# A change to a kernel

A Trainium2 kernel in raw Bass. Each change is traced through the code before it is run; then its result is given, and at the end why.

## The inputs

The reference program's inputs, by name, type and shape:

~~~text
x: float32 [3125, 256]
src: int32 [53125]
dst: int32 [53125]
edge_attr_3: float32 [53125, 3]
L0_gnn_W: float32 [256, 256]
L0_gnn_a_src: float32 [8, 32]
L0_gnn_a_dst: float32 [8, 32]
L0_gnn_edge_W: float32 [256, 3]
L0_gnn_edge_b: float32 [256]
L0_gnn_bias: float32 [256]
L1_gnn_W1l: float32 [256, 256]
L1_gnn_b1l: float32 [256]
L1_gnn_W1r: float32 [256, 256]
L1_gnn_W2l: float32 [256, 256]
L1_gnn_b2l: float32 [256]
L1_gnn_W2r: float32 [256, 256]
L1_gnn_W3l: float32 [256, 256]
L1_gnn_b3l: float32 [256]
L1_gnn_W3r: float32 [256, 256]
L2_gnn_W: float32 [256, 256]
L2_gnn_b: float32 [256]
L3_gnn_W0: float32 [256, 256]
L3_gnn_al0: float32 [4, 64]
L3_gnn_ar0: float32 [4, 64]
L3_gnn_b0: float32 [256]
L3_gnn_W1: float32 [256, 256]
L3_gnn_al1: float32 [4, 64]
L3_gnn_ar1: float32 [4, 64]
L3_gnn_b1: float32 [256]
~~~

## The kernel

This version passes the check below. Parts that the changes do not touch are left out, as marked.

~~~python
import concourse.bass as bass
from concourse import mybir
from contextlib import ExitStack
F32 = mybir.dt.float32
I32 = mybir.dt.int32
BF16 = mybir.dt.bfloat16
F16 = mybir.dt.float16
ALU = mybir.AluOpType
ACT = mybir.ActivationFunctionType
AX = mybir.AxisListType
N, E, D = 3125, 53125, 256
P = 128
FC = D // P
# ... lines 14 to 16 left out
NPAD = -(-N // (5 * P)) * 5 * P
CW = 4 * P
CHUNKS = [(0, P)] + [(lo, CW) for lo in range(P, NPAD, CW)]
NCH = len(CHUNKS)
ROW_OF = [lo // P for lo, _ in CHUNKS]
ROWS = NPAD // P
# ... lines 23 to 27 left out
NG = TILES // T
SLOTS = T + 1
LINKS = T + 2
LAYERS = [("gat_edge", 8, D + 16), ("sum", 0, D), ("sum", 0, D), ("sum", 0, D), ("sum", 0, D),
          ("gat", 4, D + 8), ("gat", 4, D + 8)]
NL = len(LAYERS)
ATT = [l for l in range(NL) if LAYERS[l][0] != "sum"]
LN_STAGES = [0, 3, 4, 6]
ROOT_STAGES = [0, 1, 2, 3]
MEAN_LAYERS = [1, 2, 3]
DEN_STAGES = [0, 3, 5, 6]
FROM_ACT_STAGES = [3, 4, 5, 6]
# ... lines 40 to 86 left out
def gnn_program(nc, a, out, stop):
    last_stage = NL - 1 if stop is None else stop
    ctx = ExitStack()
    with ctx:
        def sb(name, shape, dt=F32):
            return ctx.enter_context(nc.sbuf_tensor(name, shape, dt))
        def sem(name):
            return ctx.enter_context(nc.semaphore(name))
        xT = sb("xT", [P, FC, NPAD])
# ... lines 96 to 100 left out
        std = sb("std", [P, 2, 8])
        floor = sb("floor", [P, 9])
        norm = sb("norm", [P, NPAD])
        w_table = [sb(f"w_table{s}", [P, FC, TW if s in (0, 5, 6) else D]) for s in range(NL)]
        w_roots = sb("w_roots", [P, 3 * FC * D + 8])
        w_root = {s: w_roots[:, (s - 1) * FC * D:s * FC * D].rearrange("p (f d) -> p f d", f=FC) for s in (1, 2, 3)}
        bias = sb("bias", [P, 7, FC])
        w_enc = sb("w_enc", [4 * PARTS * PARTS, D], BF16)
        ident = sb("ident", [P, P])
# ... lines 110 to 116 stand in the diff
        head_of = {8: sb("head_of8", [8, FC, P]), 4: sb("head_of4", [4, FC, P])}
        head_col = {8: sb("head_col8", [P, FC, 8]), 4: sb("head_col4", [P, FC, 4])}
        src_idx = sb("src_idx", [P, TILES], I32)
        dst_idx = sb("dst_idx", [P, TILES], I32)
        base = sb("base", [P, NG], I32)
        last = sb("last", [1, NG], I32)
# ... lines 123 to 181 left out
        key_hot = [norm[:, k * KEYS // 2:(k + 1) * KEYS // 2].bitcast(F16) for k in range(KEY_BUFS - 1)]
# ... lines 183 to 204 left out
        resc_f = [sb(f"resc_f{p}", [P, FC + 1]) for p in range(2)]
        resc_h = [sb(f"resc_h{p}", [8, 1]) for p in range(2)]
        resc_by_f = [sb(f"resc_by_f{p}", [4, FC]) for p in range(2)]
        head_any = sb("head_any", [4, P])
        other_f = sb("other_f", [4, FC])
# ... lines 210 to 215 stand in the diff
        shift = small[:, 96:104].rearrange("p (b k) -> p b k", b=2)
        scaled_at = 4 * FC * CW + CW + 2 * 4 * D
        scaled = [rows[:, scaled_at + b * FC * CW:scaled_at + (b + 1) * FC * CW].rearrange("p (f n) -> p f n", f=FC) for b in range(2)]
        def tb(w, b):
            at = 4 * FC * CW + CW + b * 4 * w
            return rows[:, at:at + 4 * w].rearrange("p (k w) -> p k w", k=4)
# ... lines 222 to 227 left out
        ps = ctx.enter_context(nc.psum_tensor("ps", [P, 8, 512], F32))
# ... lines 229 to 240 left out
        near_ps = [ps[:, 3 * b:3 * b + 3, 0:4 * TQ].rearrange("p c (w q) -> p c w q", w=4) for b in range(2)]
        gat_resc_ps = ps[:, 0, 0:FC]
        gat_ex_ps = [ps[:, 1, b * 4 * T:(b + 1) * 4 * T].rearrange("p (t h) -> p t h", t=T) for b in range(2)]
        gat_max_ps = ps[0:32, 1, 128:256]
        gat_ps = [ps[:, 2 + b, 0:D] for b in range(2)]
# ... lines 246 to 252 stand in the diff
        scores = {l: nc.dram_tensor(f"scores{l}", (NPAD, 4 * PARTS), BF16, kind="Internal").ap() for l in (5, 6)}
        in_tiles = nc.dram_tensor("in_tiles", (NG, T * P), BF16, kind="Internal").ap()
        attr_parts = nc.dram_tensor("attr_parts", (4 * PARTS * PARTS, PAD_E), BF16, kind="Internal").ap()
        w_edge_parts = nc.dram_tensor("w_edge_parts", (PARTS, 4, D), BF16, kind="Internal").ap()
# ... lines 257 to 313 left out
        ex_ready = sem("ex_ready")
        resc_ready = sem("resc_ready")
        resc_copied = sem("resc_copied")
        dve_step = sem("dve_step")
# ... lines 318 to 329 stand in the diff
        st_ready = sem("st_ready")
        root_ready = sem("root_ready")
        root_held = sem("root_held")
        deg_held = sem("deg_held")
# ... lines 334 to 339 stand in the diff
        degree_inverse = sem("degree_inverse")
        row_ready = sem("row_ready")
        row_out = sem("row_out")
        stored = [sem("stored0"), sem("stored1")]
# ... lines 344 to 378 left out
            def then(self, ins):
                self.wait(self.done(ins))
# ... lines 381 to 403 left out
        def row_banks(i, s, last):
            nk = CHUNKS[i][1] // P
# ... lines 406 to 420 left out
        def layer_done(eng, l):
            if l in ATT:
                eng.wait_ge(added, NG * (ATT.index(l) + 1) + 1)
                eng.wait_ge(windows_done, NG * (ATT.index(l) + 1))
            else:
                eng.wait_ge(layer_added, l)
        def store_tables(sp, s):
            last = s == last_stage
            for i, (lo, n) in enumerate(CHUNKS):
                nk, b = n // P, (NCH * (s + 1) + i) % 2
                sp.wait_ge(row_out, ROWS * (s + 1) + lo // P + nk)
                w = D if last else LAYERS[s + 1][2]
                to = out if last else tables[s + 1]
                sp.dma_start(to[lo:lo + n, :].rearrange("(k p) w -> p k w", p=P), tb(w, b)[:, 0:nk, :]).then_inc(stored[b], 16)
                if not last and s + 1 in scores:
                    sp.wait_ge(split_ready, NCH * (s - 4) + i + 1)
                    sp.dma_start(scores[s + 1][lo:lo + n, :].rearrange("(k p) w -> p k w", p=P),
                                 split[:, b, 0:nk, :]).then_inc(stored[b], 16)
# ... lines 439 to 479 left out
        def edge_pe(pe, l, turns, sum_turns):
            mm = nc.tensor.matmul
            H = 8
            TH = T * H
            pe.wait_ge(row_out, ROWS * (l + 1))
            pe.wait_ge(tables_aside, TABLES_ASIDE)
            pe.wait_ge(aside, ASIDE + 16)
            def encode(m, j, h, q):
                par, turn = pair_of(j, h)
                if q == 0:
                    pe.wait_ge(attr_landed[par], 16 * (turn + 1))
# ... lines 491 to 496 left out
            def spread(m, j, h, q):
                par, turn = pair_of(j, h)
# ... lines 499 to 507 left out
            def turn_scores(n):
# ... lines 509 to 511 left out
                nc.tensor.transpose(alT_ps[0:TH, :], al3[:, 0:TH], ident[:, :]).then_inc(alT_ready, 1)
            def turn_back(n):
                wait_alone(pe, shift_ready, n + 1)
                nc.tensor.transpose(back_ps[:, 0:TH], shifted[0:TH, :], ident[0:TH, 0:TH]).then_inc(back_ready, 1)
            def rescales(n, b):
                wait_alone(pe, ex_ready, n + 1)
                mm(resc_ps[:, 0:FC], head_at8[:, :], resc8[b % 2][:, 0:FC], start=True, stop=True)
                mm(resc_ps[:, FC:FC + 1], head_sel8[:, :], resc8[b % 2][:, FC:FC + 1], start=True, stop=True).then_inc(resc_ready, 1)
# ... lines 520 to 588 left out
        def adjacency_pe(pe):
            mm = nc.tensor.matmul
            pe.wait_ge(row_out, ROWS)
# ... lines 592 to 613 left out
        def sum_pe(pe, l, turns, sum_turns):
            mm = nc.tensor.matmul
            pe.wait_ge(row_out, ROWS * (l + 1))
# ... lines 617 to 649 left out
        def gat_pe(pe, l, turns, sum_turns):
            mm = nc.tensor.matmul
# ... lines 652 to 654 left out
            pe.wait_ge(row_out, ROWS * (l + 1))
# ... lines 656 to 663 left out
            def turn_scores(n):
                wait_alone(pe, al_ready, ag + n + 1)
                nc.tensor.transpose(alT_ps[0:TH, :], al3[:, 0:TH], ident[:, :]).then_inc(alT_ready, 1)
            def turn_back(n):
                wait_alone(pe, shift_ready, ag + n + 1)
                nc.tensor.transpose(back_ps[:, 0:TH], shifted[0:TH, :], ident[0:TH, 0:TH]).then_inc(back_ready, 1)
            def rescales(n, par):
# ... lines 671 to 673 left out
                mm(gat_resc_ps, head_any[:, :], resc_by_f[par][:, :], start=True, stop=True).then_inc(resc_ready, 1)
# ... lines 675 to 716 left out
            for j in range(4):
                if j > 1:
                    pe.wait_ge(near_held, 4 * (l - 5) + j - 1)
                for w in range(4 * PARTS):
                    ins = mm(near_ps[j % 2][:, w // 4, w % 4, :], near_of_tile[:, j, :].rearrange("p (n w) -> p n w", w=4 * PARTS)[:, :, w],
# ... lines 722 to 732 left out
        def node_pe(pe, s):
            mm = nc.tensor.matmul
            cb, rb = NCH * (s + 1), ROWS * (s + 1)
            last = s == last_stage
            root = s in ROOT_STAGES and not last
            w = D if last else LAYERS[s + 1][2]
            if s >= 0:
                layer_done(pe, s)
            if s in LN_STAGES:
                lb = NCH * LN_STAGES.index(s)
            def source(i):
                lo, n = CHUNKS[i]
                if s in (1, 2):
                    return (u + t)[i % 4][:, :, 0:n]
                if s == 3 and not last:
                    return scaled[i % 2][:, :, 0:n]
                return (rT if s == 5 else xT)[:, :, lo:lo + n]
            def denominators(part):
                H = 9 if s == 0 else LAYERS[s][1]
                for k in DEN_PARTS[part]:
                    ins = nc.tensor.transpose(den_ps[part][:, k - DEN_PARTS[part][0], 0:H], den[0:H, k * P:(k + 1) * P], ident[0:H, 0:H])
                ins.then_inc(den_turned, 1)
            def factors(i):
# ... lines 756 to 761 stand in the diff
                    pe.wait_ge(from_act, NCH * FROM_ACT_STAGES.index(s) + i)
                elif i > 0:
                    pe.wait_ge(to_act, NCH * TO_ACT_STAGES.index(s) + i)
                if s == 3:
                    pe.wait_ge(degree_inverse, 1)
                    for k in range(n // P):
                        of_node = root_of_degree[:, lo // P + k:lo // P + k + 1].broadcast_to([P, P])
                        ins = mm(ps[:, 0, k * P:(k + 1) * P], of_node, ident[:, :], start=True, stop=True)
                else:
                    H = LAYERS[s][1]
                    pe.wait_ge(inv_rows, NCH * ATT.index(s) + i + 1)
                    for f in range(FC):
                        ins = mm(ps[:, f, 0:n], head_of[H][:, f, :], den[0:H, lo:lo + n], start=True, stop=True)
                ins.then_inc(den_bc, 1)
            def inverse_rows(i):
                H = LAYERS[s][1]
                pe.wait_ge(inv_ready, 2 * ATT.index(s) + (1 if i < 2 else 2))
                if i == NCH - 1:
                    pe.wait_ge(inv_rows, NCH * ATT.index(s) + 1)
# ... lines 781 to 817 stand in the diff
                if i > 0:
                    pe.wait_ge(root_held, NCH * ROOT_STAGES.index(s) + i)
                wr = w_root[s + 1] if s < 3 else w_table[4]
                x = source(i)
                for f in range(FC):
                    for k in range(FC):
                        ins = mm(ps[:, 4 + f, 0:n], wr[:, k, f * P:(f + 1) * P], x[:, k, :], start=k == 0, stop=k == 1)
                ins.then_inc(root_ready, 1)
            def table_rows(i):
                x = source(i)
                for b, held in row_banks(i, s, last):
                    if i > 0:
                        pe.wait_ge(row_out, rb + min(ROW_OF[i], ROW_OF[i - 1] + held[-1] + 1))
                    for k in held:
                        ins = table_row(x, k, ps[:, b, (k - held[0]) * D:(k - held[0]) * D + w])
                    ins.then_inc(row_ready, len(held))
            def table_row(x, k, into):
                if last:
                    for f in range(FC):
                        ins = nc.tensor.transpose(into[:, f * P:(f + 1) * P], x[:, f, k * P:(k + 1) * P], ident[:, :])
                else:
                    for f in range(FC):
                        ins = mm(into, x[:, f, k * P:(k + 1) * P], w_table[s + 1][:, f, 0:w],
# ... lines 841 to 848 left out
            if s in ATT:
                for i in range(2, NCH):
                    inverse_rows(i)
                pe.wait_ge(inv_rows, NCH * (ATT.index(s) + 1))
            if s == NL - 1:
                for x in range(NCH + 1):
                    factors(x + 1)
# ... lines 856 to 874 stand in the diff
                    if s >= 0:
                        pe.wait_ge(st_ready, NCH * s + i + 1)
                    else:
                        pe.wait_ge(x_loaded[i], 16)
                    if root:
                        roots(i)
                    table_rows(i)
        def edge_act(act, l):
            H = 8
            TH = T * H
            def hot(g, par, half):
# ... lines 886 to 892 left out
                for k in range(4 * half, 4 * half + 4):
                    ins = nc.scalar.activation(edge_hot[par][:, k, :], iota[:, 0:P], ACT.Abs, scale=-1.0,
                                               bias=local[:, bass.ds(g * T + k, 1)])
                if half == 1:
                    ins.then_inc(hot_step, 1)
                    act.wait_ge(hot_step, g + 1)
                    nc.scalar.activation(edge_hot[par], edge_hot[par], ACT.Relu, scale=-1.0, bias=unit[:, :]).then_inc(onehot_ready, 1)
            def encoded(m, q):
# ... lines 901 to 904 left out
                nc.scalar.activation(enc[:, q % 2, :, :].rearrange("p t (h d) -> p t h d", h=H)[:, :, :, 1:HEAD],
                                     enc_ps.rearrange("p t (h d) -> p t h d", h=H), ACT.Relu).then_inc(enc_copied, 1)
# ... lines 907 to 918 left out
            def rescales(n, b):
                act.wait_ge(resc_ready, n + 1)
                nc.scalar.activation(resc_f[b % 2][:, :], resc_ps, ACT.Copy).then_inc(resc_copied, 1)
            def node_sums_out(g, j):
# ... lines 923 to 925 left out
                nc.scalar.activation(edge_sums[:, j % 2, D:D + 9], edge_node_ps[j % 2][:, 0:9], ACT.Copy).then_inc(node_copied, 1)
# ... lines 927 to 959 left out
        def gat_act(act, l):
# ... lines 961 to 963 left out
            def hot(g, par):
                act.wait_ge(windows_done, ag + g - 1)
                for k in range(T):
                    ins = nc.scalar.activation(gat_hot[par][:, k, :], iota[:, 0:P], ACT.Abs, scale=-1.0,
                                               bias=local[:, bass.ds(g * T + k, 1)])
                ins.then_inc(hot_step, 1)
                act.wait_ge(hot_step, ag + g + 1)
                nc.scalar.activation(gat_hot[par], gat_hot[par], ACT.Relu, scale=-1.0, bias=unit[:, :]).then_inc(onehot_ready, 1)
# ... lines 972 to 979 left out
            def near_group(n, par):
                if not (isinstance(n, int) and n < 2):
                    act.wait_ge(er_ready, gl + n - 1)
                nc.scalar.activation(near[:, par, :, :], near_all[:, bass.ds(n * T, T), :], ACT.Copy).then_inc(near_copied, 1)
            def step(g, h, j):
# ... lines 985 to 991 left out
                nc.scalar.activation(gat_sums[:, j % 2, :], gat_node_ps[j % 2], ACT.Copy).then_inc(node_copied, 1)
            for j in range(4):
                act.wait_ge(near_turned, 4 * (l - 5) + j + 1)
                nc.scalar.activation(near_all.rearrange("p (q j) (c w) -> p j c w q", j=4, w=4)[:, j, :, :, :], near_ps[j % 2],
                                     ACT.Copy).then_inc(near_held, 1)
# ... lines 997 to 1003 left out
        def adjacency_act(act):
            def clear(c, columns):
                nc.scalar.activation(stage_words[c % 2][:, :, columns], unit[:, :].unsqueeze(2).broadcast_to([P, ROWS, columns.stop - columns.start]),
                                     ACT.Copy, scale=0.0).then_inc(stage_cleared, 1)
            act.wait_ge(tables_aside, TABLES_ASIDE)
            clear(0, slice(0, PITCH // 2))
            for j in range(PACKS):
# ... lines 1011 to 1018 left out
                for h, (lo, hi) in enumerate(HALVES):
                    nc.scalar.activation(adj_stage[c % 2][:, lo:hi, bass.ds(place_of, SPAN)],
                                         adj_ps[j % 4][:, h, 0:(hi - lo) * SPAN].rearrange("p (t n) -> p t n", n=SPAN),
                                         ACT.Copy).then_inc(adj_copied, 1)
                n = i - (CP - CLEARS)
                if n >= 0 and c + 1 < NCK:
                    if n == 0 and c == 0:
                        act.wait_ge(aside, ASIDE)
                    elif n == 0:
                        act.wait_ge(adj_stored[(c + 1) % 2], 16 * ((c + 1) // 2))
                    clear(c + 1, slice(n * CLEAR, min((n + 1) * CLEAR, PITCH // 2)))
        def node_act(act, s):
            cb, rb = NCH * (s + 1), ROWS * (s + 1)
            last = s == last_stage
            w = D if last else LAYERS[s + 1][2]
            if s in LN_STAGES:
# ... lines 1035 to 1048 stand in the diff
                nc.scalar.activation(std[:, i % 2, 0:nk].unsqueeze(2), moments[:, i % 2, 0:nk, 1:2], ACT.Sqrt,
                                     bias=eps[:, :]).then_inc(std_ready, 1)
            def normed_out(i):
                nk = CHUNKS[i][1] // P
# ... lines 1053 to 1059 stand in the diff
                if s not in FROM_ACT_STAGES or i >= NCH:
                    return
                lo, n = CHUNKS[i]
                if s == 3:
                    act.wait_ge(den_bc, NCH * DEN_STAGES.index(s) + i + 1)
                    ins = nc.scalar.activation(norm[:, lo:lo + n], ps[:, 0, 0:n], ACT.Copy)
                else:
# ... lines 1067 to 1073 stand in the diff
                    ins = nc.scalar.activation(t[i % 2][:, :, 0:n], t[i % 2][:, :, 0:n], ACT.Exp, scale=-1.0)
                ins.then_inc(from_act, 1)
            def roots_out(i):
                lo, n = CHUNKS[i]
                if s in ROOT_STAGES and not last:
                    act.wait_ge(root_ready, NCH * ROOT_STAGES.index(s) + i + 1)
                    for f in range(FC):
                        if s < 3:
                            ins = nc.scalar.activation(acc[:, f, lo:lo + n], ps[:, 4 + f, 0:n], ACT.Identity,
                                                       bias=bias[:, s + 1, f:f + 1])
                        else:
                            ins = nc.scalar.activation(acc[:, f, lo:lo + n], ps[:, 4 + f, 0:n], ACT.Copy)
                    ins.then_inc(root_held, 1)
            def rows_out(i, half):
                banks = row_banks(i, s, last)
                cut = (len(banks) + 1) // 2
                if half == 0:
                    tables_stored(act, cb + i - 2)
                for b, held in banks[:cut] if half == 0 else banks[cut:]:
                    act.wait_ge(row_ready, rb + ROW_OF[i] + held[-1] + 1)
                    nc.scalar.activation(tb(w, (cb + i) % 2)[:, held[0]:held[-1] + 1, :],
                                         ps[:, b, 0:len(held) * w].rearrange("p (k w) -> p k w", k=len(held)),
                                         ACT.Copy).then_inc(row_out, len(held))
            if s in ATT:
                for i, (lo, n) in enumerate(CHUNKS):
                    act.wait_ge(inv_turned, NCH * ATT.index(s) + i + 1)
                    nc.scalar.activation(den[0:LAYERS[s][1], lo:lo + n], ps[0:LAYERS[s][1], INV_BANKS[i], 0:n], ACT.Copy).then_inc(inv_rows, 1)
            if s == 0:
                act.wait_ge(degree_out, 2)
                nc.scalar.activation(root_of_degree[:, :], root_of_degree[:, :], ACT.Sqrt).then_inc(degree_root, 1)
            middle(0)
            if s == NL - 1:
                for x in range(NCH + 2):
                    middle(x + 1)
                    if 0 <= x - 1 < NCH:
                        deviations(x - 1)
# ... lines 1110 to 1126 stand in the diff
                    rows_out(i, 0)
                    middle(i + 1)
                    rows_out(i, 1)
        def edge_dve(dve, l, ch, turns, sum_turns):
            V = nc.vector
# ... lines 1132 to 1136 left out
            def turned_hots(x, j, h):
                par, turn = pair_of(j, h)
                dve.wait_ge(high_landed[par], 16 * (turn + 1))
                V.tensor_scalar(edge_turned[:, par, :, :].rearrange("p t e -> p (t e)"), high_row[:, par, :], rank[:, 0:1],
                                None, ALU.is_equal).then_inc(edge_turned_ready, 1)
            def products(m, q):
# ... lines 1143 to 1145 left out
                V.tensor_tensor(prod[:, q % 2, :, :], enc[:, q % 2, :, :], h_ps[:, :, H:TW], ALU.mult).then_inc(prod_ready, 1)
# ... lines 1147 to 1152 left out
            def edge_scores(n, b, h):
# ... lines 1154 to 1157 left out
                V.scalar_tensor_tensor(al3[:, 0:TH], al3[:, 0:TH], 0.2, al3[:, 0:TH], ALU.mult, ALU.max).then_inc(al_ready, 1)
            def scans(n, j, h):
                par, turn = pair_of(j, h)
                tables_landed(dve, l, par, turn)
# ... lines 1162 to 1177 left out
            def maxima(n, par, carried_at):
# ... lines 1179 to 1183 left out
                V.tensor_scalar(rescale[:, :], carry_of[:, 0:1], segmax[:, 0:1], 0.0, ALU.subtract, ALU.min).then_inc(shift_ready, 1)
                dve.sem_inc(seg_free, 1)
            def messages(g, b, half):
# ... lines 1187 to 1190 left out
                V.tensor_tensor(z, z, x[:, :, 0:H].unsqueeze(3).broadcast_to([P, 4, H, D // H]), ALU.mult).then_inc(msg_ready, 1)
            def rescale_node(g, par):
# ... lines 1193 to 1200 left out
                V.tensor_tensor(dcol, dcol, resc_f[par][0:H, FC:FC + 1], ALU.mult).then_inc(rescaled, 1)
# ... lines 1202 to 1302 left out
        def sum_dve(dve, l, turns, sum_turns, more_turns):
            V = nc.vector
            mean = l in MEAN_LAYERS
# ... lines 1306 to 1308 left out
            for c in range(NCK):
# ... lines 1310 to 1315 left out
                if mean:
                    V.tensor_tensor(weighed[c % 2][:, :, 0:width], summed,
                                    norm[:, bass.ds(node, width)].unsqueeze(1).broadcast_to([P, FC, width]), ALU.mult).then_inc(window_weighed, 1)
                    dve.wait_ge(window_weighed, NCK * MEAN_LAYERS.index(l) + c + 1)
# ... lines 1320 to 1323 left out
            def window(w):
                steps = [0]
                def then(ins):
                    steps[0] += 1
                    ins.then_inc(more_step, 1)
                    dve.wait_ge(more_step, more_turns.now() * MORE_STEPS + steps[0])
# ... lines 1330 to 1336 left out
                turn, back, keys = more_at[:, 2:3], more_at[:, 3:4], more_at[:, 4:8]
# ... lines 1338 to 1349 left out
                V.tensor_tensor(more_lo_hot, iota16[:, 0:P].unsqueeze(1).broadcast_to([P, PACK, P]),
                                lo_of[:, bass.ds(j * PACK, PACK)].unsqueeze(2).broadcast_to([P, PACK, P]), ALU.is_equal).then_inc(more_ready, 1)
# ... lines 1352 to 1370 left out
        def gat_dve(dve, l, ch, turns, sum_turns):
# ... lines 1372 to 1382 left out
            def edge_scores(n, b, h):
# ... lines 1384 to 1387 left out
                V.scalar_tensor_tensor(al3[:, 0:TH], al[:, 0:TH], 0.2, al[:, 0:TH], ALU.mult, ALU.max).then_inc(al_ready, 1)
# ... lines 1389 to 1414 left out
            def messages(g, b, half):
# ... lines 1416 to 1418 left out
                V.tensor_tensor(x[:, :, 0:D].rearrange("p t (h d) -> p t h d", h=H), x[:, :, 0:D].rearrange("p t (h d) -> p t h d", h=H),
                                gat_ex_ps[b % 2][:, 4 * half:4 * half + 4, :].unsqueeze(3).broadcast_to([P, 4, H, D // H]), ALU.mult).then_inc(msg_ready, 1)
            def rescale_node(g, par, node):
# ... lines 1422 to 1426 left out
                V.tensor_tensor(dcol, dcol, resc_h[par][0:H, :], ALU.mult).then_inc(rescaled, 1)
# ... lines 1428 to 1491 left out
        def node_dve(dve, s, ch):
            V = nc.vector
            rb = ROWS * (s + 1)
            last = s == last_stage
            layer_done(dve, s)
            H = 9 if s == 0 else LAYERS[s][1]
            if s in LN_STAGES:
                lb = NCH * LN_STAGES.index(s)
            if s in FROM_ACT_STAGES:
                fb = NCH * FROM_ACT_STAGES.index(s)
            def both(x):
                return x.unsqueeze(1).broadcast_to([P, FC, x.shape[-1]])
            def reciprocals(part):
# ... lines 1505 to 1507 left out
                x, of = inv[:, at.start:at.stop, 0:H], den_ps[part][:, :, 0:H]
                dve.wait_ge(den_turned, 2 * ATT.index(s) + part + 1)
                if s == 0:
                    V.tensor_scalar(root_of_degree[:, at.start:at.stop].unsqueeze(2), of[:, :, 8:9], 1.0, None, ALU.add).then_inc(degree_out, 1)
                    ch.then(V.tensor_tensor(x, of, floor[:, :].unsqueeze(1).broadcast_to([P, len(at), 9]), ALU.max))
                else:
                    ch.then(V.tensor_scalar(x, of, 1e-30, None, ALU.max))
                V.reciprocal(x, x).then_inc(inv_ready, 1)
            def inputs(i):
                if i >= NCH:
                    return
                lo, n = CHUNKS[i]
# ... lines 1520 to 1526 stand in the diff
                    ch.then(V.tensor_tensor(x, acc[:, :, lo:lo + n], ps[:, 0:FC, 0:n], ALU.mult))
                    for f in range(FC):
                        ins = V.scalar_tensor_tensor(x[:, f, :], x[:, f, :], bias[:, s, f:f + 1],
                                                     (rT if s == 6 else xT)[:, f, lo:lo + n], ALU.add, ALU.add)
                    if s == 0:
                        ins.then_inc(v_ready, 1)
                    else:
                        ins.then_inc(to_act, 1)
                elif s == 3:
                    V.tensor_tensor(x, acc[:, :, lo:lo + n], xT[:, :, lo:lo + n], ALU.add).then_inc(v_ready, 1)
                else:
                    V.tensor_tensor(x, acc[:, :, lo:lo + n], both(norm[:, lo:lo + n]), ALU.mult).then_inc(to_act, 1)
            def elu(i, into):
                n = CHUNKS[i][1]
                return V.scalar_tensor_tensor(into, t[i % 2][:, :, 0:n], -1.0, u[i % 2][:, :, 0:n], ALU.add, ALU.max)
            def residual(i):
                if s not in (4, 6):
                    return
                lo, n = CHUNKS[i]
                x, r = u[i % 2][:, :, 0:n], xT[:, :, lo:lo + n]
# ... lines 1547 to 1568 stand in the diff
                ins.then_inc(var_ready, 1)
            def row_shifts(i):
                nk = CHUNKS[i][1] // P
                dve.wait_ge(std_ready, lb + i + 1)
# ... lines 1573 to 1589 stand in the diff
                reciprocals(1)
                inputs(0)
            if s == 0:
                dve.wait_ge(degree_root, 1)
                V.reciprocal(root_of_degree[:, :], root_of_degree[:, :]).then_inc(degree_inverse, 1)
            if s == NL - 1:
                for x in range(NCH + 2):
                    inputs(x + 1)
                    if x < NCH:
                        residual(x)
                    if 0 <= x - 1 < NCH:
                        row_moments(x - 1)
# ... lines 1602 to 1617 stand in the diff
                    elu(i, rT[:, :, lo:lo + n]).then_inc(st_ready, 1)
                    inputs(i + 1)
            else:
                for i, (lo, n) in enumerate(CHUNKS):
                    if i >= 4:
                        dve.wait_ge(row_ready, rb + ROW_OF[i - 3])
                    V.tensor_scalar((u + t)[i % 4][:, :, 0:n], acc[:, :, lo:lo + n], 0.0, None, ALU.max).then_inc(st_ready, 1)
            ch.flat()
            if not last:
# ... lines 1627 to 1631 left out
        def _(sp):
# ... lines 1633 to 1645 left out
            for i, (lo, n) in enumerate(CHUNKS):
                sp.dma_start(xT[:, :, lo:lo + n], a["xT"][:, lo:lo + n].rearrange("(f p) n -> p f n", p=P)).then_inc(x_loaded[i], 16)
# ... lines 1648 to 1650 left out
            load_index(last[:, :], a["last_row"])
# ... lines 1652 to 1684 left out
            def inverses_out():
# ... lines 1686 to 1689 left out
                sp.dma_start(norm[:, :], inverse_degrees[0:1, :].partition_broadcast(P)).then_inc(norm_loaded, 16)
            def load_adjacency(l):
                for c in range(NCK):
                    for q in range(NQ):
# ... lines 1694 to 1696 left out
                        elif q < 3:
                            sp.wait_ge(row_ready, ROWS * (l + 1))
# ... lines 1699 to 1705 left out
            def edge_tables(x, h, par):
# ... lines 1707 to 1727 left out
                for j in range(2):
                    sp.dma_start(pens[32 * j:32 * j + 32, par, :], pen_rows[bass.ds(x * T, T), :].unsqueeze(1).broadcast_to([T, 4, PENS])
                                 ).then_inc(seg_landed[par], 16)
                    sp.dma_start(edge_pen_row[32 * j:32 * j + 2, par, :, 1:T + 1],
                                 pen_ends[:, bass.ds(x * T, T)].unsqueeze(1).broadcast_to([2, 4, T])).then_inc(seg_landed[par], 16)
            for l in ATT:
# ... lines 1734 to 1736 left out
                def seg(g, j, l=l, H=H):
# ... lines 1738 to 1740 left out
                    sp.dma_start(gat_pens[j][0:T * H, :],
                                 pen_rows[bass.ds(g * T, T), :].unsqueeze(1).broadcast_to([T, H, PENS])).then_inc(gat_seg_landed[j], 16)
                    sp.dma_start(gat_pen_row[:, j, :, 1:T + 1],
                                 pen_ends[:, bass.ds(g * T, T)].unsqueeze(1).broadcast_to([2, H, T])).then_inc(gat_seg_landed[j], 16)
# ... lines 1745 to 1765 left out
        def _(pool):
# ... lines 1767 to 1794 left out
            def split_rows(l):
                for i, (lo, n) in enumerate(CHUNKS):
                    nk, b, at = n // P, (NCH * l + i) % 2, lo // P
                    wait_alone(pool, row_out, ROWS * l + at + nk)
# ... lines 1799 to 1803 left out
                    nc.gpsimd.tensor_tensor(to[2], x, to[1], ALU.subtract).then_inc(parts_ready, 1)
            def split_scores(l):
                for i, (lo, n) in enumerate(CHUNKS):
                    nk, b = n // P, (NCH * l + i) % 2
                    wait_alone(pool, row_out, ROWS * l + lo // P + nk)
# ... lines 1809 to 1849 left out
        def _(pe):
            mm = nc.tensor.matmul
# ... lines 1852 to 1878 left out
        def _(act):
# ... lines 1880 to 1883 left out
            for l in range(n_edge_layers):
                if LAYERS[l][0] == "gat_edge":
                    edge_act(act, l)
                elif LAYERS[l][0] == "gat":
                    gat_act(act, l)
                node_act(act, l)
        @block.vector
        def _(dve):
# ... lines 1892 to 1898 stand in the diff
            V.memset(den[:, :], 0.0)
            dve.wait_ge(consts, CONSTS)
            def score_columns(n, H):
                for j in range(2):
                    for k in range(FC):
                        ins = V.tensor_scalar(st[:, k, 16 * n + j * H:16 * n + (j + 1) * H], head_col[H][:, k, :],
                                              part[n][:, 0, D + 2 * j + k:D + 2 * j + k + 1], None, ALU.mult)
# ... lines 1906 to 1920 left out
            V.tensor_tensor(by_group(local), by_group(dst_idx), base[:, :].unsqueeze(2).broadcast_to([P, NG, T]), ALU.subtract)
            ch.then(V.tensor_tensor(windows[:, :], last[:, :], base[0:1, :], ALU.subtract))
# ... lines 1923 to 1927 left out
            V.scalar_tensor_tensor(lo_of[:, :], src_tile, -float(P), src_idx[:, :], ALU.mult, ALU.add)
            ch.then(V.tensor_tensor(by_pack(off), by_pack(dst_idx), pack[:, :].unsqueeze(2).broadcast_to([P, PACKS, PACK]), ALU.subtract))
            ch.then(V.scalar_tensor_tensor(in_row[:, :], src_tile, float(SPAN), off[:, :], ALU.mult, ALU.add))
            ch.then(V.tensor_scalar(key[:, :], off[:, :], float(SPAN), float(KEYS), ALU.is_ge, ALU.mult))
# ... lines 1932 to 1992 left out
            for l in range(n_edge_layers):
                dve.wait_ge(row_out, ROWS * (l + 1))
# ... lines 1995 to 2057 left out
~~~

## The check

Each version is built for the chip and then run in the instruction-level simulator with its race detector on. The run must end, and the outputs must be finite and agree with the reference within bounds. A version can fail by a data race, a semaphore race, a deadlock, NaN or inf, wrong values, a read of memory that it has not written, or a refusal by the build. The simulator fills memory that was never written with NaN and refuses most reads of bytes that still belong to an earlier tile.

## Change 1, to the kernel above

~~~diff
--- before.py
+++ after.py
@@ -110,7 +110,6 @@
         iota = sb("iota", [P, T * P])
         rank = sb("rank", [P, 1])
         ident16 = sb("ident16", [P, P], BF16)
-        mean_w = sb("mean_w", [P, P])
         eps = sb("eps", [P, 1])
         unit = sb("unit", [P, 1])
         one = sb("one", [1, 1])
@@ -210,6 +209,7 @@
         part = [rows[:, i * FC * CW:(i + 1) * FC * CW].rearrange("p (f n) -> p f n", f=FC) for i in range(4)]
         u, t = [part[0], part[1]], [part[2], part[3]]
         st = part[3]
+        y_node = [x.rearrange("p f n -> p (f n)").rearrange("p (k d) -> p k d", k=4) for x in t]
         small = rows[:, 4 * FC * CW:4 * FC * CW + CW]
         stats = small[:, 0:48].rearrange("p (b k s) -> p b k s", b=2, k=4)
         moments = small[:, 64:80].rearrange("p (b k s) -> p b k s", b=2, k=4)
@@ -246,7 +246,8 @@
         gat_den_ps = [ps[0:4, 2 + b, D:D + P] for b in range(2)]
         edge_den_ps = [ps[0:9, 2 + b, D:D + P] for b in range(2)]
         den_ps = [ps[:, 6 + b, 0:9 * len(x)].rearrange("p (k h) -> p k h", h=9) for b, x in enumerate(DEN_PARTS)]
-        turned_ps = [ps[:, 4 + 2 * b:6 + 2 * b, :].rearrange("p c (k d) -> p (c k) d", d=D) for b in range(2)]
+        turned_ps = [ps[:, 2 + 2 * b:4 + 2 * b, :].rearrange("p c (k d) -> p (c k) d", d=D) for b in range(3)]
+        of_node_ps = turned_ps[0]
         gat_node_ps = [ps[:, 6 + b, 0:D + 4] for b in range(2)]
         edge_node_ps = [ps[:, 6 + b, 0:TW] for b in range(2)]
         tables = {l: nc.dram_tensor(f"table{l}", (NPAD, LAYERS[l][2]), F32, kind="Internal").ap() for l in ATT}
@@ -318,12 +319,8 @@
         inv_ready = sem("inv_ready")
         den_bc = sem("den_bc")
         v_ready = sem("v_ready")
-        mean_ready = sem("mean_ready")
-        c_ready = sem("c_ready")
-        sq_ready = sem("sq_ready")
         var_ready = sem("var_ready")
         diag_ready = sem("diag_ready")
-        rstd_ready = sem("rstd_ready")
         std_ready = sem("std_ready")
         to_act = sem("to_act")
         from_act = sem("from_act")
@@ -334,6 +331,12 @@
         den_turned = sem("den_turned")
         inv_turned = sem("inv_turned")
         inv_rows = sem("inv_rows")
+        u_turned = sem("u_turned")
+        normed_ready = sem("normed_ready")
+        turned_back = sem("turned_back")
+        copied_back = sem("copied_back")
+        half_copied = sem("half_copied")
+        half_held = sem("half_held")
         below_ready = sem("below_ready")
         degree_out = sem("degree_out")
         degree_root = sem("degree_root")
@@ -756,6 +759,8 @@
                 if s not in DEN_STAGES or i >= NCH:
                     return
                 lo, n = CHUNKS[i]
+                if i > 1 and s in (0, 3):
+                    copies_made(i - 2)
                 if i > 0 and s == 0:
                     pe.wait_ge(v_ready, lb + i)
                 elif i > 0 and s == 3:
@@ -781,37 +786,37 @@
                 for k in range(CHUNKS[i][1] // P):
                     ins = mm(ps[0:H, INV_BANKS[i], k * P:(k + 1) * P], inv[:, ROW_OF[i] + k, 0:H], ident[:, :], start=True, stop=True)
                 ins.then_inc(inv_turned, 1)
-            def mean(i):
-                n = CHUNKS[i][1]
+            def turn(i):
                 pe.wait_ge(v_ready, lb + i + 1)
+                if i > 0:
+                    pe.wait_ge(normed_ready, NCH * LN_STAGES.index(s) + i)
+                for k in range(CHUNKS[i][1] // P):
+                    for f in range(FC):
+                        ins = nc.tensor.transpose(of_node_ps[:, k, f * P:(f + 1) * P], u[i % 2][:, f, k * P:(k + 1) * P], ident[:, :])
+                ins.then_inc(u_turned, 1)
+            def copies_made(i):
+                pe.wait_ge(st_ready, NCH * s + i + 1)
+                pe.wait_ge(copied_back, lb + i + 1)
+            def turn_normed(i):
+                pe.wait_ge(normed_ready, lb + i + 1)
+                if i > 0:
+                    copies_made(i - 1)
+                if s == 0 and i + 1 < NCH:
+                    pe.wait_ge(v_ready, lb + i + 2)
+                elif s == 3 and i + 1 < NCH:
+                    pe.wait_ge(from_act, NCH * FROM_ACT_STAGES.index(s) + i + 2)
                 for f in range(FC):
-                    ins = mm(ps[:, 3, 0:n], mean_w[:, :], u[i % 2][:, f, 0:n], start=f == 0, stop=f == 1)
-                ins.then_inc(mean_ready, 1)
-            def variance(i):
-                n = CHUNKS[i][1]
-                pe.wait_ge(sq_ready, lb + i + 1)
-                if i > 0:
-                    pe.wait_ge(st_ready, NCH * s + i)
-                for k in range(n // P):
-                    for f in range(FC):
-                        ins = mm(ps[:, 2, k:k + 1], t[i % 2][:, f, k * P:(k + 1) * P], mean_w[:, 0:1],
-                                 start=f == 0, stop=f == 1)
-                ins.then_inc(var_ready, 1)
-            def spread_rstd(i):
-                n = CHUNKS[i][1]
-                pe.wait_ge(diag_ready, lb + i + 1)
-                for k in range(n // P):
-                    ins = mm(ps[:, 2, k * P:(k + 1) * P], std[:, i % 2, 4 + k:5 + k].broadcast_to([P, P]), ident[:, :],
-                             start=True, stop=True)
-                ins.then_inc(rstd_ready, 1)
+                    for k in range(CHUNKS[i][1] // P):
+                        ins = nc.tensor.transpose(ps[:, f, k * P:(k + 1) * P], y_node[i % 2][:, k, f * P:(f + 1) * P], ident[:, :])
+                ins.then_inc(turned_back, 1)
             def turned(i):
                 n = CHUNKS[i][1]
                 pe.wait_ge(v_ready, lb + i + 1)
-                if i >= 2:
-                    pe.wait_ge(row_out, rb + ROW_OF[i - 1])
+                if i >= 3:
+                    pe.wait_ge(row_out, rb + ROW_OF[i - 2])
                 for k in range(n // P):
                     for f in range(FC):
-                        ins = nc.tensor.transpose(turned_ps[i % 2][:, k, f * P:(f + 1) * P], u[i % 2][:, f, k * P:(k + 1) * P], ident[:, :])
+                        ins = nc.tensor.transpose(turned_ps[i % 3][:, k, f * P:(f + 1) * P], u[i % 2][:, f, k * P:(k + 1) * P], ident[:, :])
                 ins.then_inc(row_ready, n // P)
             def roots(i):
                 n = CHUNKS[i][1]
@@ -856,19 +861,17 @@
                     if x >= 1:
                         turned(x - 1)
             elif s in LN_STAGES:
-                for x in range(NCH + 2):
-                    if 0 <= x - 1 < NCH:
-                        variance(x - 1)
+                for x in range(NCH + 1):
+                    if x < NCH:
+                        turn(x)
                     factors(x + 1)
+                    if x >= 1:
+                        copies_made(x - 1)
+                        if root:
+                            roots(x - 1)
+                        table_rows(x - 1)
                     if x < NCH:
-                        mean(x)
-                    if 0 <= x - 1 < NCH:
-                        spread_rstd(x - 1)
-                    if x >= 2:
-                        pe.wait_ge(st_ready, NCH * s + x - 1)
-                        if root:
-                            roots(x - 2)
-                        table_rows(x - 2)
+                        turn_normed(x)
             else:
                 for i in range(NCH):
                     factors(i + 1)
@@ -1035,14 +1038,22 @@
                 lb = NCH * LN_STAGES.index(s)
             if s in FROM_ACT_STAGES:
                 fb = NCH * FROM_ACT_STAGES.index(s)
-            def squares(i):
-                n = CHUNKS[i][1]
-                act.wait_ge(c_ready, lb + i + 1)
-                nc.scalar.activation(t[i % 2][:, :, 0:n], u[i % 2][:, :, 0:n], ACT.Square).then_inc(sq_ready, 1)
-            def stds(i):
+            def normed(i):
                 nk = CHUNKS[i][1] // P
-                act.wait_ge(var_ready, lb + i + 1)
-                nc.scalar.activation(std[:, i % 2, 0:nk], ps[:, 2, 0:nk], ACT.Sqrt, bias=eps[:, :]).then_inc(std_ready, 1)
+                act.wait_ge(diag_ready, lb + i + 1)
+                for k in range(nk):
+                    ins = nc.scalar.activation(y_node[i % 2][:, k, :], of_node_ps[:, k, :], ACT.Identity,
+                                               scale=std[:, i % 2, 4 + k:5 + k], bias=shift[:, i % 2, k:k + 1])
+                ins.then_inc(normed_ready, 1)
+            def copy_back(i):
+                lo, n = CHUNKS[i]
+                act.wait_ge(turned_back, lb + i + 1)
+                ins = nc.scalar.activation(xT[:, 0, lo:lo + n], ps[:, 0, 0:n], ACT.Copy)
+                if s == 3:
+                    ins.then_inc(half_copied, 1)
+                    act.wait_ge(half_held, i + 1)
+                    ins = nc.scalar.activation(xT[:, 1, lo:lo + n], ps[:, 1, 0:n], ACT.Copy)
+                ins.then_inc(copied_back, 1)
             def deviations(i):
                 nk = CHUNKS[i][1] // P
                 act.wait_ge(var_ready, lb + i + 1)
@@ -1053,7 +1064,7 @@
                 act.wait_ge(diag_ready, lb + i + 1)
                 tables_stored(act, cb + i - 2)
                 for k in range(nk):
-                    ins = nc.scalar.activation(tb(w, (cb + i) % 2)[:, k, :], turned_ps[i % 2][:, k, :], ACT.Identity,
+                    ins = nc.scalar.activation(tb(w, (cb + i) % 2)[:, k, :], turned_ps[i % 3][:, k, :], ACT.Identity,
                                                scale=std[:, i % 2, 4 + k:5 + k], bias=shift[:, i % 2, k:k + 1])
                 ins.then_inc(row_out, nk)
             def middle(i):
@@ -1067,7 +1078,7 @@
                     act.wait_ge(to_act, NCH * TO_ACT_STAGES.index(s) + i + 1)
                 if s == 4:
                     for f in range(FC):
-                        ins = nc.scalar.activation(t[i % 2][:, f, 0:n], u[i % 2][:, f, 0:n], ACT.Relu, bias=bias[:, 4, f:f + 1])
+                        ins = nc.scalar.activation(u[i % 2][:, f, 0:n], u[i % 2][:, f, 0:n], ACT.Relu, bias=bias[:, 4, f:f + 1])
                 if s in (5, 6):
                     nc.scalar.activation(t[i % 2][:, :, 0:n], u[i % 2][:, :, 0:n], ACT.Relu, scale=-1.0).then_inc(below_ready, 1)
                     act.wait_ge(below_ready, NCH * (s - 5) + i + 1)
@@ -1110,17 +1121,18 @@
                     if x >= 2:
                         normed_out(x - 2)
             elif s in LN_STAGES:
-                for x in range(NCH + 2):
-                    if 0 <= x - 1 < NCH:
-                        stds(x - 1)
+                for x in range(NCH + 1):
                     if x < NCH:
-                        squares(x)
-                    if x >= 2:
-                        roots_out(x - 2)
-                        rows_out(x - 2, 0)
+                        deviations(x)
                     middle(x + 1)
-                    if x >= 2:
-                        rows_out(x - 2, 1)
+                    if x < NCH:
+                        normed(x)
+                    if x >= 1:
+                        roots_out(x - 1)
+                        rows_out(x - 1, 0)
+                        rows_out(x - 1, 1)
+                    if x < NCH:
+                        copy_back(x)
             else:
                 for i in range(NCH):
                     roots_out(i)
@@ -1520,7 +1532,7 @@
                 x = u[i % 2][:, :, 0:n]
                 if i > 1 and s == NL - 1:
                     dve.wait_ge(row_ready, rb + ROW_OF[i - 1])
-                elif i > 1:
+                elif i > 1 and s == 5:
                     dve.wait_ge(st_ready, NCH * s + i - 1)
                 if s in ATT:
                     dve.wait_ge(den_bc, NCH * DEN_STAGES.index(s) + i + 1)
@@ -1547,22 +1559,15 @@
                 dve.wait_ge(from_act, fb + i + 1)
                 if s == 6:
                     ch.then(elu(i, x))
-                V.tensor_tensor(x, t[i % 2][:, :, 0:n] if s == 4 else x, r, ALU.add).then_inc(v_ready, 1)
-            def centred(i):
-                n = CHUNKS[i][1]
-                x = u[i % 2][:, :, 0:n]
-                dve.wait_ge(mean_ready, lb + i + 1)
-                V.tensor_tensor(x, x, both(ps[:, 3, 0:n]), ALU.subtract).then_inc(c_ready, 1)
-            def diagonals(i):
-                n = CHUNKS[i][1]
-                nk = n // P
-                dve.wait_ge(std_ready, lb + i + 1)
-                V.reciprocal(std[:, i % 2, 4:4 + nk], std[:, i % 2, 0:nk]).then_inc(diag_ready, 1)
+                V.tensor_tensor(x, x, r, ALU.add).then_inc(v_ready, 1)
             def row_moments(i):
                 nk = CHUNKS[i][1] // P
-                dve.wait_ge(row_ready, rb + ROW_OF[i] + nk)
+                if s == NL - 1:
+                    dve.wait_ge(row_ready, rb + ROW_OF[i] + nk)
+                else:
+                    dve.wait_ge(u_turned, lb + i + 1)
                 for k in range(nk):
-                    ins = V.bn_stats(stats[:, i % 2, k, :], turned_ps[i % 2][:, k, :])
+                    ins = V.bn_stats(stats[:, i % 2, k, :], (turned_ps[i % 3] if s == NL - 1 else of_node_ps)[:, k, :])
                 ch.then(ins)
                 for k in range(nk):
                     ins = V.bn_aggr(moments[:, i % 2, k, :], stats[:, i % 2, k, :])
@@ -1573,17 +1578,18 @@
                 ch.then(V.reciprocal(std[:, i % 2, 4:4 + nk], std[:, i % 2, 0:nk]))
                 V.scalar_tensor_tensor(shift[:, i % 2, 0:nk].unsqueeze(2), moments[:, i % 2, 0:nk, 0:1], -1.0,
                                        std[:, i % 2, 4:4 + nk].unsqueeze(2), ALU.mult, ALU.mult).then_inc(diag_ready, 1)
-            def normed(i):
+            def held(i):
                 lo, n = CHUNKS[i]
-                x = xT[:, :, lo:lo + n]
-                dve.wait_ge(rstd_ready, lb + i + 1)
-                ins = V.tensor_tensor(x, u[i % 2][:, :, 0:n], both(ps[:, 2, 0:n]), ALU.mult)
-                if s == 3 and not last:
+                dve.wait_ge(turned_back, lb + i + 1)
+                if s == 3:
+                    dve.wait_ge(from_act, fb + i + 1)
                     if i > 1:
                         dve.wait_ge(row_ready, rb + ROW_OF[i - 1])
-                    dve.wait_ge(from_act, fb + i + 1)
-                    ch.then(ins)
-                    ins = V.tensor_tensor(scaled[i % 2][:, :, 0:n], x, both(norm[:, lo:lo + n]), ALU.mult)
+                    V.tensor_tensor(scaled[i % 2][:, 1, 0:n], ps[:, 1, 0:n], norm[:, lo:lo + n], ALU.mult).then_inc(half_held, 1)
+                    dve.wait_ge(half_copied, i + 1)
+                    ins = V.tensor_tensor(scaled[i % 2][:, 0, 0:n], ps[:, 0, 0:n], norm[:, lo:lo + n], ALU.mult)
+                else:
+                    ins = V.tensor_copy(xT[:, 1, lo:lo + n], ps[:, 1, 0:n])
                 ins.then_inc(st_ready, 1)
             if s in ATT + [3, 4]:
                 reciprocals(0)
@@ -1602,16 +1608,14 @@
                     if x >= 2:
                         row_shifts(x - 2)
             elif s in LN_STAGES:
-                for x in range(NCH + 1):
-                    if x < NCH:
-                        residual(x)
-                    if x >= 1:
-                        diagonals(x - 1)
-                    if x < NCH:
-                        centred(x)
-                    if x >= 1:
-                        normed(x - 1)
+                residual(0)
+                for x in range(NCH):
+                    row_moments(x)
                     inputs(x + 1)
+                    row_shifts(x)
+                    if x + 1 < NCH:
+                        residual(x + 1)
+                    held(x)
             elif s == 5:
                 for i, (lo, n) in enumerate(CHUNKS):
                     dve.wait_ge(from_act, fb + i + 1)
@@ -1892,7 +1896,6 @@
             V = nc.vector
             ch = Steps(dve, dve_step)
             dve.sem_inc(added, 1)
-            V.memset(mean_w[:, :], 1.0 / D)
             V.memset(eps[:, :], EPS)
             V.memset(unit[:, :], 1.0)
             V.memset(one[:, :], 1.0)
~~~

### Trace

1. Hunks in order.
- `mean_w` goes. `y_node` is a view of `t`, 4 x 256 words per partition.
- `turned_ps` becomes three bank pairs (2-3, 4-5, 6-7). `of_node_ps` is banks 2-3.
- Four semaphores go and six come.
- PE: `factors` gains `copies_made(i - 2)`. `turn`, `copies_made` and `turn_normed` replace `mean`, `variance` and `spread_rstd`. `turned` rotates by 3. The loop is NCH+1 trips.
- ACT: `normed` and `copy_back` replace `squares` and `stds`. Stage 4's `middle` writes `u` in place. The loop is reordered.
- DVE: the `inputs` wait is narrowed to s == 5. `row_moments` serves both forms. `held` replaces `normed`. The loop is reordered. The memset of `mean_w` goes.

2. Names and shapes. `y_node[b]` flattens a contiguous [P, 2, 512] block to 1024 words and cuts it 4 x 256. Chunk 0 has nk = 1, so words 0..255 are written by `normed(0)` and exactly those are read by `turn_normed(0)`. All printed uses of `mean_w` are removed. Space shrinks by 512 bytes per partition. The semaphore total rises by 2; the full list is left out. Transposes write fp32 to PSUM, and ACT and DVE read PSUM with at most one PSUM input per DVE instruction (`scaled` takes `ps` and `norm`). All are legal.

3. Values. The old path subtracted a mean and scaled by a reciprocal root. The new one forms `shift = -mean * rstd` and Identity(scale * x + shift), transposed back: bank f holds feature half f with nodes on the free axis, matching `xT[:, f, ...]`. ACT writes half 0, DVE half 1. In stage 3 ACT writes both halves and DVE writes both halves of `scaled`, which `source` reads when not last. Values agree.

4. Stage 0, x = 0. PE `turn(0)` needs v_ready lb+1 from `inputs(0)`. `factors(1)` needs v_ready lb+1, so DVE has left banks 0,1. DVE `row_moments(0)` needs u_turned lb+1, then `inputs(1)` gives v_ready lb+2. ACT `deviations(0)` follows var_ready, `row_shifts(0)` follows std_ready, and `normed(0)` follows diag_ready. `turn_normed(0)` waits normed_ready lb+1 and v_ready lb+2. Could it overwrite factors(1) before DVE reads them? `pe.wait_ge(v_ready, lb + i + 2)` closes that.

5. Stage 0, x = 1. `turn(1)` rewrites banks 2-3: normed_ready lb+1 covers ACT, and the bn_stats reads precede diag_ready through the chain. `factors(2)` rewrites banks 0,1 only after st_ready and copied_back of chunk 0. `roots(0)` uses 4,5. ACT at x = 1 does deviations(1), normed(1), roots_out(0), rows_out(0), copy_back(1); PE reaches roots(0) and table_rows(0) before turn_normed(1). No cycle.

6. Middle trip x = 3. PE `factors(4)` wants `copies_made(2)`: turned_back for chunk 2 was issued at x = 2, and ACT `copy_back(2)` comes after `rows_out(1)`, fed by `table_rows(1)` at PE x = 2. `table_rows(2)` wants row_out of chunk 1, produced at ACT x = 2. Last trip x = NCH: `turn` is skipped, factors returns, `copies_made(NCH-1)` is satisfied, and ACT does roots_out and rows_out. Counts end at NCH per stage, matching lb for stages 0, 3 and 4.

7. `u` reuse without the st_ready wait. `inputs(2)` rewrites `u[0]`, last read by PE `turn(0)`. It follows `row_moments(1)`, whose u_turned lb+2 covers turn(0) as well, since matmuls complete in order. In stage 4 ACT rewrites `u` after to_act, and `residual` reads after from_act. The removed wait is replaced.

8. `t` reuse. `normed(2)` rewrites `t[0]`, read by `turn_normed(0)`; ACT already waited turned_back lb+1 in `copy_back(0)`. In stage 4 nothing else writes `t`, since `middle` now uses `u`.

9. Stage 3 half exchange. ACT reads bank 0 while DVE reads bank 1. ACT reads bank 1 only after half_held, DVE reads bank 0 only after half_copied. Each increments before waiting on the other, so there is neither a lock nor a collision. The Trainium skill's PSUM page makes two engines on one bank and quadrant an error even for reads; here the banks always differ. `factors(2)` writes bank 0 after `copies_made(0)`. `turn_normed(i)` waits from_act i+2, which is `middle(i + 1)`, issued before `normed(i)` on ACT.

10. `scaled[0]` for chunk 2: `held(2)` waits row_ready rb+ROW_OF[1], so table_rows(0), and the earlier roots(0), are complete. PE issues those at x = 1, ahead of turn_normed(2). Closed.

11. In stages 0, 1 and 2 `held` or ACT can lag each other: consumers need both xT halves. PE waits both in `copies_made`. Later layers on DVE pass `row_out`, which follows them.

12. `stats`, `moments`, `shift`, `std`. `row_shifts(2)` overwrites std[.., 4+k] and shift of buffer 0, read by `normed(0)`. DVE passed turned_back lb+1 in `held(0)`, which follows normed_ready. `moments[0]` was read by deviations(0), and std_ready was awaited. `small` lies between `part` and `tb`, so stages 0, 3 and 4 have no printed overlap; `scaled_at` starts past it.

13. Stage 6 with three pairs. `turned(3)` rewrites banks 2-3 after row_out rb+ROW_OF[1], which is chunk 0. Does depth 3 expose shift[0]? `row_shifts(2)` awaits std_ready of deviations(2) at ACT x = 3, behind normed_out(0) at x = 2. The skill's ACT queue is strict FIFO. Closed. Banks 2-3 and 6-7 were last used by inverses and denominators; `inv_rows` NCH * (index + 1) is awaited before the loop.

14. `row_banks` is left out. Stage 0 formerly held 0,1 (factors), 2,3 (statistics) and 4,5 (roots), so rows there sit in 6,7. Stage 3 formerly left bank 1 free, and stage 4 (w = 264, one row per bank) needs four banks with 2,3 taken. If either used 0 or 1, `turn_normed` would clash. Stage 4's non-root rows fit in 4-7, but the printed lines do not settle it.

15. Weighing: no cycle, uncovered reuse or wrong count was found. The riskiest new accesses are the shared banks 0,1, closed by `copies_made` together with the v_ready/from_act waits in `turn_normed`. The unseen `row_banks` remains the main doubt. The forecast is a pass.

Verdict before the run: it passes the check (chance of passing: 82 in 100).

### Result

The version passed the check. It also gave the right result on a Trainium2 chip.

## Why change 1 passed

A near version failed with a data race:

~~~text
PsumBankConflict: PSUM bank conflict (core 0): DVE READ(ps) and the earlier Activation READ(ps) both use PSUM bank 0, partitions 0-31, and nothing orders them: the earlier instruction is Activation instruction #1505 and engine DVE is only synchronized with Activation instructions through #1504.
Prior Instruction I-27034 : ACT Activation wait:S[turned_back]>=8 out=[dt.float32@xT_set:[[6400, 128], [3200, 2], [1, 128]]] in=[dt.float32@ps_set:[[4096, 128], [512, 2], [1, 128]], 0, 1, 0] func=ActivationFunctionType.Copy  update:S[copied_back]++1
[cut]
~~~

From that version to this one:

~~~diff
--- before.py
+++ after.py
@@ -336,4 +336,6 @@
         turned_back = sem("turned_back")
         copied_back = sem("copied_back")
+        half_copied = sem("half_copied")
+        half_held = sem("half_held")
         below_ready = sem("below_ready")
         degree_out = sem("degree_out")
@@ -1047,6 +1049,10 @@
                 lo, n = CHUNKS[i]
                 act.wait_ge(turned_back, lb + i + 1)
-                of = slice(0, FC if s == 3 else 1)
-                nc.scalar.activation(xT[:, of, lo:lo + n], ps[:, of, 0:n], ACT.Copy).then_inc(copied_back, 1)
+                ins = nc.scalar.activation(xT[:, 0, lo:lo + n], ps[:, 0, 0:n], ACT.Copy)
+                if s == 3:
+                    ins.then_inc(half_copied, 1)
+                    act.wait_ge(half_held, i + 1)
+                    ins = nc.scalar.activation(xT[:, 1, lo:lo + n], ps[:, 1, 0:n], ACT.Copy)
+                ins.then_inc(copied_back, 1)
             def deviations(i):
                 nk = CHUNKS[i][1] // P
@@ -1580,5 +1586,7 @@
                     if i > 1:
                         dve.wait_ge(row_ready, rb + ROW_OF[i - 1])
-                    ins = V.tensor_tensor(scaled[i % 2][:, :, 0:n], ps[:, 0:FC, 0:n], both(norm[:, lo:lo + n]), ALU.mult)
+                    V.tensor_tensor(scaled[i % 2][:, 1, 0:n], ps[:, 1, 0:n], norm[:, lo:lo + n], ALU.mult).then_inc(half_held, 1)
+                    dve.wait_ge(half_copied, i + 1)
+                    ins = V.tensor_tensor(scaled[i % 2][:, 0, 0:n], ps[:, 0, 0:n], norm[:, lo:lo + n], ALU.mult)
                 else:
                     ins = V.tensor_copy(xT[:, 1, lo:lo + n], ps[:, 1, 0:n])
~~~

The weakest place is the stage 3 copy-back. After `turn_normed`, ACT and DVE are both released by `turned_back`, and both need PSUM banks 0 and 1.

In the near version ACT read both banks with `ps[:, of, 0:n]`, while DVE read `ps[:, 0:FC, 0:n]`. Nothing ordered the two reads. Its message names an ACT Copy over two banks that waits for `turned_back` >= 8. With NCH = 7 that is lb + 1 for stage 3, chunk 0, and the 128-wide access agrees. The DVE reader is printed without an instruction. It is the `scaled` product: in the printed stage 3 loop no other DVE instruction reads bank 0, and the version that splits this read and the ACT Copy passes.

This version splits the reads. ACT takes bank 0 while DVE takes bank 1. ACT then waits `half_held` at i + 1 before bank 1, and DVE waits `half_copied` at i + 1 before bank 0. Each engine increments before it waits, so no cycle forms. In stages 0 and 4 ACT reads only bank 0 and DVE only bank 1.

The message states the checker's rule: two unordered reads of one bank and partition group by two engines conflict. The Trainium skill's PSUM page says of the chip that two engines on one bank and quadrant at once, read against read too, raise `PSUM_COLLISION`. The near version was not run on a chip.

The trace in hindsight. The forecast was right. Step 9 decided it: it followed the bank exchange and closed both the collision and the possible deadlock. Step 15 then named `copies_made` and the `turn_normed` waits as the closing lines; those order PE's rewrites, while `half_copied` and `half_held` order the two readers.

Step 11 is false in "In stages 0, 1 and 2 `held`": `held` is called in stages 0, 3 and 4, and stages 1 and 2 are not in `LN_STAGES`.

Step 14 rested on the left-out `row_banks`, and step 13 partly on the left-out `INV_BANKS` and `DEN_PARTS`. The simulator pass shows no bank conflict there in the checked run. The chip's right result is separate evidence, from its own run.

To carry over. When a change makes two engines drain the same PSUM banks after one semaphore, check that no two unordered accesses share a bank and quadrant, reads included. If they swap halves, check that each engine increments before it waits.
